# A change to a kernel

A Trainium2 kernel in raw Bass. Each change is traced through the code before it is run; then its result is given, and at the end why.

## The inputs

From the reference program:

~~~python
kernel_name = 'mk_conv_attn_hybrid_d2_conv_nhwc256_r4_e3a4cd'
~~~

The reference program's inputs, by name, type and shape:

~~~text
x: float32 [8, 56, 56, 64]
L0_conv_W1: float32 [32, 64, 4]
L0_conv_B1: float32 [32, 4]
L0_conv_G1: float32 [32, 4]
L0_conv_Be1: float32 [32, 4]
L0_conv_M1: float32 [32, 4]
L0_conv_V1: float32 [32, 4]
L0_conv_W2: float32 [32, 3, 3, 4, 4]
L0_conv_B2: float32 [32, 4]
L0_conv_G2: float32 [32, 4]
L0_conv_Be2: float32 [32, 4]
L0_conv_M2: float32 [32, 4]
L0_conv_V2: float32 [32, 4]
L0_conv_W3: float32 [32, 4, 64]
L0_conv_B3: float32 [32, 64]
L0_conv_G3: float32 [32, 64]
L0_conv_Be3: float32 [32, 64]
L0_conv_M3: float32 [32, 64]
L0_conv_V3: float32 [32, 64]
L1_attn_W_qkv: float32 [192, 64]
L1_attn_W_proj: float32 [64, 64]
L1_attn_b_proj: float32 [64]
L1_attn_temperature: float32 [1]
L1_ffn_W_gat: float32 [64, 16]
L1_ffn_att_src: float32 [4, 4]
L1_ffn_att_dst: float32 [4, 4]
L1_ffn_b_gat: float32 [16]
L1_ffn_ln_gamma: float32 [16]
L1_ffn_ln_beta: float32 [16]
L1_ffn_W1: float32 [4, 64, 128]
L1_ffn_b1: float32 [4, 128]
L1_ffn_W2: float32 [4, 128, 64]
L1_ffn_b2: float32 [4, 64]
L1_ffn_edge_index: int32 [2, 262144]
~~~

## The kernel

This version passes the check below. Parts that the changes do not touch are left out, as marked.

~~~python
from contextlib import ExitStack
import numpy as np
import concourse.bass as bass
from concourse import mybir
F32 = mybir.dt.float32
BF16 = mybir.dt.bfloat16
I32 = mybir.dt.int32
ALU = mybir.AluOpType
ACT = mybir.ActivationFunctionType
AX = mybir.AxisListType
N, H, W, C = 8, 56, 56, 64
PATHS, DP = 32, 4
CHUNKS = PATHS * C // 128
ROWS = 8
TILES = H // ROWS
PIX = ROWS * W
SUB = 4
TOK = PIX // SUB
TOKENS = N * H * W
BN_EPS, LN_EPS = 1e-3, 1e-5
HEADS, HD = 8, 8
HALO = 3
QROWS = QCOLS = 4
QB = QROWS * QCOLS
WIN = QROWS + 2 * HALO
KEYS = WIN * WIN
STRIPS = H // QROWS
BLOCKS = W // QCOLS
SPIX = QROWS * W
FEATURES = QROWS + 16
KROWS = C + FEATURES
PH, PW = H + 2 * HALO, W + 2 * HALO
def ahead(n, t, k):
    return n + (t + k) // TILES, (t + k) % TILES
def wait(eng, semaphore, value):
    if not isinstance(value, int) or value > 0:
        eng.wait_ge(semaphore, value)
class Link:
    def __init__(self, eng, semaphore):
        self.eng, self.semaphore, self.n = eng, semaphore, 0
    def __call__(self, instruction):
        self.n += 1
        instruction.then_inc(self.semaphore, 1)
        self.eng.wait_ge(self.semaphore, self.n)
class Strip:
    def __init__(self, turn, par):
        self.turn, self.par, self.i = turn, par, turn * 2 + par
    def step(self, k):
        return Strip(self.turn + (self.par + k) // 2, (self.par + k) % 2)
def mask_features():
    far = -float(2 ** 100)
    keys = np.zeros((STRIPS, FEATURES, WIN, PW), np.float32)
    for s in range(STRIPS):
        for ky in range(WIN):
            row = QROWS * s + ky - HALO
            for j in range(QROWS):
                if abs(ky - HALO - j) > HALO or not 0 <= row < H:
                    keys[s, j, ky, :] = far
    for x in range(PW):
        near = {c % 16 for c in range(W) if abs(c - (x - HALO)) <= HALO} if 0 <= x - HALO < W else set()
        for j in range(16):
            if j not in near:
# ... lines 63 to 71 stand in the diff
LOW = EF // 128
SRC_BITS = 15
def partition_signs():
    bits = (np.arange(128)[:, None] >> np.arange(8)) & 1
    cols = [bits[:, 0]] + [bits[:, j - 1] ^ bits[:, j] for j in range(1, 7)] + [bits[:, 6]]
    return (1 - 2 * np.stack(cols, axis=1)).astype(np.float32)
EXPERTS, GHEADS = 4, 4
GH = GHEADS * EXPERTS
# ... lines 80 to 82 left out
JC = 7
# ... lines 84 to 86 left out
FC = 128
NFC = EF // FC
HOT = 8
AHEAD = 4
STATE = 2 * GHEADS + GH
# ... lines 92 to 104 left out
class Sort:
# ... lines 106 to 128 left out
    def vector_steps(self, dve, bank):
        now, steps, turns = 0, 0, 0
        out = []
        def one(kind, args, now, steps, turns, half):
            if half == 0:
                wait(dve, self.stepped, steps)
                wait(dve, self.turn_done, turns * self.ROUNDS)
# ... lines 136 to 149 left out
        def copy_back(now, turns, r):
            dve.wait_ge(self.turn_ready, turns * self.ROUNDS + r + 1)
            size = LOW // self.ROUNDS
            dve.tensor_copy(self.buffers[1 - now][:].rearrange("h (p l) -> h l p", l=LOW)[:, r * size:(r + 1) * size, :],
                            bank[:].rearrange("h (l p) -> h l p", p=128)).then_inc(self.turn_done, 1)
# ... lines 155 to 168 left out
        slot, at = 0, {}
# ... lines 170 to 173 left out
    def turn(self, pe, bank, ident, now, steps, turns, r):
        pe.wait_ge(self.stepped, steps)
        wait(pe, self.turn_done, turns * self.ROUNDS + r)
# ... lines 177 to 181 left out
def conv_phase(nc, io, t1_dram, q_dram, kpad_dram, vpad_dram, sorted_dram):
    with ExitStack() as ctx:
        sb = lambda name, shape, dt=F32: ctx.enter_context(nc.sbuf_tensor(name, shape, dt))
        ps = lambda name, shape: ctx.enter_context(nc.psum_tensor(name, shape, F32))
        semaphores = []
        def sem(name):
            semaphores.append(ctx.enter_context(nc.semaphore(name)))
            return semaphores[-1]
        ident = sb("c_ident", [128, 128])
# ... lines 191 to 196 left out
        pair = sb("c_pair", [128, 2])
# ... lines 198 to 222 left out
        t1 = sb("t1", [TOK, TILES, SUB, C])
# ... lines 224 to 249 left out
        const_in = sem("const_in")
# ... lines 251 to 265 left out
        t1_view = t1_dram.rearrange("(n t s p) c -> n t p s c", n=N, t=TILES, s=SUB)
        xc_view = io["x_ch"].rearrange("c n (t q) -> n t c q", t=TILES)
        N_CONST = 13
# ... lines 269 to 277 left out
        with nc.Block() as block:
            @block.sync
            def _(sp):
                loads = [(ident[:], io["ident"]), (pathmask[:], io["pathmask"]), (fold[:], io["fold"]),
# ... lines 282 to 289 left out
                for dst, src in loads:
                    sp.dma_start(dst, src).then_inc(const_in, 16)
# ... lines 292 to 318 left out
                def image(n, last):
                    for t in range(TILES):
                        if not last:
                            sp.wait_ge(u_done, n * TILES + t + 1)
                            load_x(n + 1, t)
                        stores(n, t)
# ... lines 325 to 338 left out
            def _(pe):
# ... lines 340 to 405 left out
                def image(n, first, last):
                    for t in range(TILES):
                        if not (last and t + 3 >= TILES):
                            reduce_1x1(*ahead(n, t, 3))
                        others = {}
                        if not (first and t == 0):
                            others[FOLD_AT] = lambda at=ahead(n, t, -1): to_tokens(*at)
                        if not (first and t <= 1):
                            others[TURN_AT] = lambda at=ahead(n, t, -2): z_to_channels(*at)
                            others[PROJECT_AT] = lambda at=ahead(n, t, -2): project(*at)
                        expand(n, t, [] if last and t + 2 >= TILES else conv3(*ahead(n, t, 2)), others)
# ... lines 417 to 429 left out
            def _(act):
# ... lines 431 to 441 left out
                def h1_relu(n, t):
                    g = n * TILES + t
                    act.wait_ge(a1_ready, g + 1)
                    act.activation(h1[:, ROWS * t + 1:ROWS * (t + 1) + 1, 1:W + 1],
                                   psH1[:, 0:PIX].rearrange("p (y x) -> p y x", x=W),
                                   ACT.Relu, bias=s1[:, 1:2], scale=s1[:, 0:1]).then_inc(h1_done, 1)
                def h2_relu(n, t):
                    act.wait_ge(c_ready, n * TILES + t + 1)
                    act.activation(h2[:, SLOT[t]], psH2[:, 0:PIX], ACT.Relu, bias=s2[:, 1:2], scale=s2[:, 0:1]).then_inc(h2_done, 1)
# ... lines 451 to 464 left out
                def relu(n, t, first):
# ... lines 466 to 468 left out
                    act.activation(t1[:, t], usum[:], ACT.Relu).then_inc(t1_done, 1)
# ... lines 470 to 476 left out
                def qkv(n, t, first):
# ... lines 478 to 488 left out
                    act.activation(v[:, t], psV[0:TOK, 0:SUB * C].rearrange("p (s c) -> p s c", c=C), ACT.Copy).then_inc(v_done, 1)
                def image(n, first, last):
                    for t in range(TILES):
                        if not (last and t + 3 >= TILES):
                            h1_relu(*ahead(n, t, 3))
                        if not (last and t + 1 >= TILES):
                            second_part(*ahead(n, t, 1))
                            store_parts(*ahead(n, t, 1))
                        if not (first and t == 0):
                            relu(*ahead(n, t, -1), first)
                        if not (first and t <= 1):
                            turned(*ahead(n, t, -2))
                        if not (last and t + 1 >= TILES):
                            stack_parts(*ahead(n, t, 1))
                        if not (first and t <= 1):
                            qkv(*ahead(n, t, -2), first)
                        if not (last and t + 2 >= TILES):
                            h2_relu(*ahead(n, t, 2))
                        if not (first and t == 0):
                            layernorm(*ahead(n, t, -1))
# ... lines 509 to 526 left out
            def _(dve):
                dve.wait_ge(const_in, 16 * N_CONST)
# ... lines 529 to 563 left out
                dve.tensor_tensor(w3p[:, 2, :].rearrange("p (a c) -> p a c", a=2), w3r[:], w3p[:, 1, :].rearrange("p (a c) -> p a c", a=2), ALU.subtract).then_inc(weights, 1)
                base = link.n
                LN_STEPS = 6
                def layernorm_ops(n, t):
# ... lines 568 to 575 left out
                    def total():
                        dve.wait_ge(t1_done, g + 1)
                        dve.tensor_reduce(st(0), t1[:, t], AX.X, ALU.add).then_inc(ln_step, 1)
# ... lines 579 to 581 left out
                    def center():
                        dve.wait_ge(ln_step, at(2))
                        dve.tensor_tensor(cen[:], t1[:, t], bc(1), ALU.add).then_inc(ln_step, 1)
                    def square():
                        dve.wait_ge(ln_step, at(3))
                        dve.tensor_tensor(sq[:], cen[:], cen[:], ALU.mult).then_inc(ln_step, 1)
                    def squares():
                        dve.wait_ge(ln_step, at(4))
                        dve.tensor_reduce(st(2), sq[:], AX.X, ALU.add).then_inc(ln_step, 1)
# ... lines 591 to 593 left out
                    def inverse():
                        dve.wait_ge(std_done, g + 1)
                        dve.reciprocal(st(5), st(4)).then_inc(ln_step, 1)
                    def scale():
# ... lines 598 to 610 left out
                def rest(n, t):
                    g = n * TILES + t
                    dve.wait_ge(part_done[0], g + 1)
                    wait(dve, split_done, g)
                    dve.tensor_tensor(h2r[:], h2[:, SLOT[t]], h2p[:, SLOT[t], 0], ALU.subtract).then_inc(rest_done, 1)
                def last_part(n, t):
                    g = n * TILES + t
                    dve.wait_ge(part_done[1], g + 1)
                    dve.tensor_tensor(h2p[:, SLOT[t], 2], h2r[:], h2p[:, SLOT[t], 1], ALU.subtract).then_inc(split_done, 1)
                def tile(n, t, pending):
                    g = n * TILES + t
                    for c in range(CHUNKS):
                        for k, at in enumerate(SORT_SLOTS):
                            if at == c and g * len(SORT_SLOTS) + k in sort_at:
                                sort_at.pop(g * len(SORT_SLOTS) + k)()
                        if g + 1 < N * TILES:
# ... lines 627 to 645 left out
                for n in range(N):
                    for t in range(TILES):
                        tile(n, t, [] if n == 0 and t == 0 else layernorm_ops(*ahead(n, t, -1)))
                for op in layernorm_ops(N - 1, TILES - 1):
# ... lines 650 to 652 left out
        clear(nc, semaphores)
def attention_phase(nc, io, t1_dram, q_dram, kpad_dram, vpad_dram, t2_dram):
    with ExitStack() as ctx:
        sb = lambda name, shape, dt=F32: ctx.enter_context(nc.sbuf_tensor(name, shape, dt))
        sb2 = lambda name, shape: [sb(f"{name}{i}", shape) for i in range(2)]
        ps = lambda name, shape: ctx.enter_context(nc.psum_tensor(name, shape, F32))
        semaphores = []
# ... lines 660 to 748 stand in the diff
                    pool.wait_ge(kq_loaded[par], 48 * (st.turn + 1))
# ... lines 750 to 776 stand in the diff
                def scores(st):
                    i, par = st.i, st.par
# ... lines 779 to 785 stand in the diff
                                          q_exp[par][:, blk].rearrange("k h m -> k (h m)"),
                                          keys[par][:].rearrange("k (y x) -> k y x", x=PW)[:, :, x:x + WIN],
                                          start=True, stop=True)
# ... lines 789 to 796 stand in the diff
                                             prob[par][:, blk * KEYS:(blk + 1) * KEYS], ident[:])
                        m.then_inc(pt_ready, 1)
# ... lines 799 to 902 stand in the diff
    with ExitStack() as ctx:
        sb = lambda name, shape, dt=F32: ctx.enter_context(nc.sbuf_tensor(name, shape, dt))
        sem = lambda name: ctx.enter_context(nc.semaphore(name))
        key = sb("i_key", [128, EF], I32)
        dst = sb("i_dst", [128, EF], I32)
        part_i = sb("i_part", [128, EF], I32)
        dstf = sb("i_dstf", [128, EF])
        out = sb("i_out", [128, NFC, 6, FC])
        first = sb("i_first", [128, 1], I32)
        ends = sb("i_ends", [128, 2])
        const_in = sem("const_in"); step = sem("step"); digits = sem("digits"); limits = sem("limits"); stored = sem("stored")
        chunks = lambda a: a[:].rearrange("p (k f) -> p k f", f=FC)
        with nc.Block() as block:
            @block.sync
            def _(sp):
                sp.dma_start(key[:].bitcast(F32), key_dram).then_inc(const_in, 16)
                sp.wait_ge(digits, 1)
                sp.dma_start(digit_dram.rearrange("k p d f -> p k d f"), out[:, :, 4:6, :]).then_inc(stored, 16)
                sp.dma_start(first_dram, first[:]).then_inc(stored, 16)
# ... lines 922 to 926 left out
            def _(dve):
                done = Link(dve, step)
                dve.wait_ge(const_in, 16)
# ... lines 930 to 934 left out
                dve.tensor_copy(first[:], dst[:, 0:1])
# ... lines 936 to 946 left out
def table_phase(nc, io, t2_dram, z_dram, table_dram, adst_dram):
    with ExitStack() as ctx:
        sb = lambda name, shape, dt=F32: ctx.enter_context(nc.sbuf_tensor(name, shape, dt))
        sb2 = lambda name, shape: [sb(f"{name}{i}", shape) for i in range(2)]
        ps = lambda name, shape: ctx.enter_context(nc.psum_tensor(name, shape, F32))
        sem = lambda name: ctx.enter_context(nc.semaphore(name))
        ident = sb("t_ident", [128, 128])
# ... lines 954 to 956 left out
        t2 = sb2("t_t2", [128, JC, C])
        cen = sb2("t_cen", [128, JC, C])
        sq = sb2("t_sq", [128, JC, C])
        z = sb2("t_z", [128, JC, C])
        stat = sb2("t_stat", [128, 6, JC])
# ... lines 962 to 968 left out
        const_in = sem("const_in"); weights = sem("weights")
        loaded = [sem(f"loaded{i}") for i in range(2)]
        stored = [sem(f"stored{i}") for i in range(2)]
        step = sem("step"); cen_done = sem("cen_done"); sq_done = sem("sq_done"); var_done = sem("var_done")
        std_done = sem("std_done"); inv_done = sem("inv_done"); z_done = sem("z_done")
        zt_ready = sem("zt_ready"); zt_done = sem("zt_done"); row_ready = sem("row_ready"); row_done = sem("row_done")
        t2_view = t2_dram.rearrange("(p k j) c -> k p j c", p=128, j=JC)
# ... lines 976 to 978 left out
        PARTS = [(0, 4), (4, JC)]
# ... lines 980 to 983 left out
        with nc.Block() as block:
            @block.sync
            def _(sp):
                sp.dma_start(ident[:], io["ident"]).then_inc(const_in, 16)
                sp.dma_start(wg[:, 0:GH], io["wgat"]).then_inc(const_in, 16)
                for k, name in enumerate(("att_src", "att_dst")):
                    sp.dma_start(att[:, k, :], io[name].rearrange("(a h) e -> a (h e)", a=1).to_broadcast([C, GH])).then_inc(const_in, 16)
                sp.dma_start(t2[0][:], t2_view[0]).then_inc(loaded[0], 16)
                sp.dma_start(t2[1][:], t2_view[1]).then_inc(loaded[1], 16)
# ... lines 993 to 999 left out
                with sp.Fori(0, NCH // 2 - 1) as turn:
                    for par in range(2):
                        sp.wait_ge(cen_done, turn * 2 + par + 1)
                        sp.dma_start(t2[par][:], t2_view[turn * 2 + par + 2]).then_inc(loaded[par], 16)
# ... lines 1004 to 1009 left out
            def _(dve):
                dve.wait_ge(const_in, 64)
# ... lines 1012 to 1019 left out
                def layernorm(turn, par):
# ... lines 1021 to 1023 left out
                    dve.tensor_reduce(st(0), t2[par][:], AX.X, ALU.add).then_inc(step, 1)
# ... lines 1025 to 1030 left out
                    dve.tensor_reduce(st(2), sq[par][:], AX.X, ALU.add).then_inc(step, 1)
# ... lines 1032 to 1034 left out
                    dve.reciprocal(st(5), st(4)).then_inc(inv_done, 1)
                every_chunk(dve, layernorm)
            @block.gpsimd
            def _(pool):
                def squares_and_scale(turn, par):
# ... lines 1040 to 1042 left out
                    pool.wait_ge(inv_done, k + 1)
# ... lines 1044 to 1079 left out
def edge_phase(nc, io, z_dram, table_dram, adst_dram, digit_dram, edge_dram, node_dram, first_dram, b_dram, state_dram, y_dram):
    with ExitStack() as ctx:
        sb = lambda name, shape, dt=F32: ctx.enter_context(nc.sbuf_tensor(name, shape, dt))
        sb2 = lambda name, shape, dt=F32: [sb(f"{name}{i}", shape, dt) for i in range(2)]
        sem = lambda name: ctx.enter_context(nc.semaphore(name))
# ... lines 1085 to 1098 left out
        row = [sb(f"e_row{i}", [128, FC, ROW]) for i in range(AHEAD)]
# ... lines 1100 to 1103 left out
        part = sb("e_part", [128, FC, GH])
# ... lines 1105 to 1113 left out
        const_in = sem("const_in"); weights_in = sem("weights_in"); zeroed = sem("zeroed"); b_zeroed = sem("b_zeroed"); b_placed = sem("b_placed")
# ... lines 1115 to 1120 left out
        GROUPS = FC // HOT
        b_filled = sem("b_filled"); summed = sem("summed"); leaked = sem("leaked"); maxed = sem("maxed")
# ... lines 1123 to 1132 left out
        with nc.Block() as block:
# ... lines 1134 to 1202 left out
            def _(dve):
# ... lines 1204 to 1239 left out
                def scans(turn, s):
# ... lines 1241 to 1243 left out
                    st, last = state[par], state[1 - par][:, FC - 1, :]
# ... lines 1245 to 1348 left out
def join_phase(nc, io, state_dram, node_dram, first_dram, ends_dram, sums_dram):
    with ExitStack() as ctx:
        sb = lambda name, shape, dt=F32: ctx.enter_context(nc.sbuf_tensor("j_" + name, shape, dt))
        sem = lambda name: ctx.enter_context(nc.semaphore(name))
        ident = sb("ident", [128, 128]); last_pos = sb("last_pos", [128, 1])
# ... lines 1354 to 1366 left out
        sums = sb("sums", [128, 128, STATE])
# ... lines 1368 to 1370 left out
        const_in = sem("const_in"); ix_in = sem("ix_in"); widened = sem("widened"); turned = sem("turned"); step = sem("step")
# ... lines 1372 to 1376 left out
        with nc.Block() as block:
# ... lines 1378 to 1408 left out
            def _(dve):
# ... lines 1410 to 1420 left out
                dve.tensor_copy(wide[:, 3:5, :], ends[:].unsqueeze(2).to_broadcast([128, 2, GH])).then_inc(widened, 1)
# ... lines 1422 to 1455 left out
                dve.tensor_tensor(fdrop[:, 1, :], head_of(0), fixed[:, 0:GHEADS], ALU.subtract).then_inc(fix_limited, 1)
# ... lines 1457 to 1463 left out
            def _(pe):
                pe.wait_ge(const_in, 64)
# ... lines 1466 to 1474 left out
            def _(act):
                act.wait_ge(limited, 1)
                act.activation(weight[:], drop[:], ACT.Exp).then_inc(exped, 1)
                act.wait_ge(fix_limited, 1)
                act.activation(fw[:], fdrop[:], ACT.Exp).then_inc(fix_exped, 1)
def output_phase(nc, io, table_dram, adst_dram, sums_dram, y_dram, t2_dram, out_dram):
    with ExitStack() as ctx:
        sb = lambda name, shape, dt=F32: ctx.enter_context(nc.sbuf_tensor("g_" + name, shape, dt))
        sem = lambda name: ctx.enter_context(nc.semaphore(name))
        SLOTS, NCH = 4, JT // JC
        row = sb("row", [128, JT, ROW]); adst = sb("adst", [128, JT, GHEADS]); sums = sb("sums", [128, JT, STATE])
        consts = sb("consts", [128, 3, GH])
# ... lines 1487 to 1493 left out
        t2 = [sb(f"t2_{i}", [128, JC, C]) for i in range(SLOTS)]
# ... lines 1495 to 1503 left out
        t2_view = t2_dram.rearrange("(p k j) c -> k p j c", p=128, j=JC)
# ... lines 1505 to 1510 left out
        def scale(eng, turn, s):
            k = turn * SLOTS + s
            return eng.tensor_tensor(scaled[s % 2][:].rearrange("p j e c -> p (j e) c"), y[s][:].rearrange("p j e c -> p (j e) c"),
                                     gate[:].rearrange("p j e -> p (j e)")[:, bass.ds(k * (JC * EXPERTS), JC * EXPERTS)]
                                     .unsqueeze(2).to_broadcast([128, JC * EXPERTS, C]), ALU.mult).then_inc(scale_done[s % 2], 1)
        with nc.Block() as block:
            @block.sync
            def _(sp):
                sp.dma_start(row[:], by_token(table_dram)).then_inc(rows_in, 16)
                sp.dma_start(adst[:], by_token(adst_dram)).then_inc(rows_in, 16)
                sp.dma_start(sums[:], by_token(sums_dram)).then_inc(rows_in, 16)
                for k, name in enumerate(("b_gat", "ln_gamma", "ln_beta")):
                    sp.dma_start(consts[:, k, :], io[name].rearrange("(a h) -> a h", a=1).to_broadcast([128, GH])).then_inc(rows_in, 16)
                def load(turn, s):
                    sp.dma_start(y[s][:].rearrange("p j e c -> p j (e c)"), y_view[turn * SLOTS + s]).then_inc(y_in[s], 16)
                    sp.dma_start(t2[s][:], t2_view[turn * SLOTS + s]).then_inc(y_in[s], 16)
# ... lines 1527 to 1540 left out
            def _(dve):
# ... lines 1542 to 1547 left out
                dve.tensor_tensor(drop[:, 1], top[:], score[:], ALU.subtract).then_inc(dropped, 1)
# ... lines 1549 to 1578 left out
                dve.tensor_tensor(rel[:], best[:], along(high[:], EXPERTS), ALU.subtract).then_inc(related, 1)
# ... lines 1580 to 1583 left out
                done(dve.reciprocal(high[:], high[:]))
                dve.tensor_tensor(gate[:], gate[:], along(high[:], EXPERTS), ALU.mult).then_inc(gated, 1)
                dve.wait_ge(gated, 1)
                with dve.Fori(0, NCH // SLOTS) as turn:
                    for s in range(SLOTS):
                        use = turn * (SLOTS // 2) + s // 2
                        if s % 2 == 0:
                            dve.wait_ge(y_in[s], (turn + 1) * 32)
                            dve.wait_ge(mixed, turn * SLOTS + s)
                            scale(dve, turn, s)
                        dve.wait_ge(scale_done[s % 2], use + 1)
                        dve.wait_ge(res_ready[s % 2], use)
                        dve.tensor_reduce(mix[s % 2][:], scaled[s % 2][:].rearrange("p j e c -> p j c e"), AX.X, ALU.add)\
                           .then_inc(mixed, 1)
            @block.gpsimd
            def _(pool):
                pool.wait_ge(gated, 1)
                def add(turn, s):
# ... lines 1602 to 1604 left out
                    pool.tensor_tensor(res[s][:], mix[s % 2][:], t2[s][:], ALU.add).then_inc(res_ready[s % 2], 1)
                with pool.Fori(0, NCH // SLOTS) as turn:
                    for s in range(0, SLOTS, 2):
# ... lines 1608 to 1610 left out
                        scale(pool, turn, s + 1)
# ... lines 1612 to 1614 left out
            def _(act):
                act.wait_ge(dropped, 1)
                act.activation(weight[:], drop[:], ACT.Exp).then_inc(weighed, 1)
# ... lines 1618 to 1620 left out
                act.activation(gate[:], rel[:], ACT.Exp).then_inc(exped, 1)
def host_layout(inputs):
# ... lines 1623 to 1627 left out
    out = {
        "x": f(x),
        "x_ch": f(x.reshape(N, H * W, C).transpose(2, 0, 1)),
# ... lines 1631 to 1634 left out
        "bn3": f(np.stack([conv(k + "3").reshape(CHUNKS, 128).T for k in ("B", "G", "Be", "M", "V")], axis=1)),
        "bn3e": f(np.stack([np.repeat(conv(k + "3"), DP, axis=0) for k in ("G", "V")], axis=1)),
        "wqkv": f(g("L1_attn_W_qkv").T),
        "temperature": f(g("L1_attn_temperature")),
        "ident": np.eye(128, dtype=np.float32),
        "pathmask": np.kron(np.eye(PATHS), np.ones((DP, 1))).astype(np.float32),
        "pair": np.tile(np.kron(np.eye(2), np.ones((DP, 1))), (CHUNKS, 1)).astype(np.float32),
        "fold": np.concatenate([np.eye(C)] * 2).astype(np.float32),
# ... lines 1643 to 1648 stand in the diff
    out["wgat"], out["att_src"], out["att_dst"] = f(ffn("W_gat")), f(ffn("att_src")), f(ffn("att_dst"))
    for name in ("b_gat", "ln_gamma", "ln_beta"):
        out[name] = f(ffn(name))
    out["ffn_w1"] = f(ffn("W1").transpose(1, 0, 2))
    out["ffn_b1"] = f(ffn("b1").T)
    out["ffn_w2"] = f(ffn("W2").transpose(1, 0, 2))
    out["ffn_b2"] = f(ffn("b2").reshape(1, EXPERTS * C))
# ... lines 1656 to 1661 left out
def build_program(nc, io, out):
    dram = lambda name, shape, dt=F32: nc.dram_tensor("scratch_" + name, shape, dt, kind="Internal").ap()
    t1 = dram("t1", [TOKENS, C]); t2 = dram("t2", [TOKENS, C])
    q = dram("q", [C, N, H * W]); kpad = dram("kpad", [C, N, PH, PW]); vpad = dram("vpad", [N, PH, PW, C])
# ... lines 1666 to 1668 left out
    first = dram("first", [128, 1], I32); ends = dram("ends", [128, 2])
    b = dram("b", [EDGES, GHEADS]); state = dram("state", [EDGES, STATE]); sums = dram("sums", [TOKENS, STATE])
    y = dram("y", [TOKENS, EXPERTS * C])
    conv_phase(nc, io, t1, q, kpad, vpad, ordered)
    attention_phase(nc, io, t1, q, kpad, vpad, t2)
    index_phase(nc, io, ordered, digit, edge, first, ends)
    table_phase(nc, io, t2, z, table, adst)
    edge_phase(nc, io, z, table, adst, digit, edge, node, first, b, state, y)
    join_phase(nc, io, state, node, first, ends, sums)
    output_phase(nc, io, table, adst, sums, y, t2, out)
def kernel(**inputs):
# ... lines 1680 to 1682 left out
    arrays, io = {}, {}
    for name, a in host_layout(inputs).items():
        arrays["in_" + name] = a
        io[name] = nc.dram_tensor("in_" + name, a.shape, mybir.dt.from_np(a.dtype), kind="ExternalInput").ap()
    out = nc.dram_tensor("out", [N, H, W, C], F32, kind="ExternalOutput").ap()
# ... lines 1688 to 1690 left out
~~~

## The check

Each version is built for the chip and then run in the instruction-level simulator with its race detector on. The run must end, and the outputs must be finite and agree with the reference within bounds. A version can fail by a data race, a semaphore race, a deadlock, NaN or inf, wrong values, a read of memory that it has not written, or a refusal by the build. The simulator fills memory that was never written with NaN and refuses most reads of bytes that still belong to an earlier tile.

## Change 1, to the kernel above

~~~diff
--- before.py
+++ after.py
@@ -63,9 +63,9 @@
                 keys[:, QROWS + j, :, x] = far
     queries = np.zeros((FEATURES, BLOCKS, HEADS, QROWS, QCOLS), np.float32)
     for j in range(QROWS):
-        queries[j, :, :, j, :] = 1
+        queries[j, :, :, j, :] = -1
     for x in range(W):
-        queries[QROWS + x % 16, x // QCOLS, :, :, x % QCOLS] = 1
+        queries[QROWS + x % 16, x // QCOLS, :, :, x % QCOLS] = -1
     return keys.reshape(STRIPS, FEATURES, WIN * PW), queries.reshape(FEATURES, BLOCKS, HEADS, QB)
 EDGES = 262144
 EF = EDGES // 128
@@ -660,89 +660,95 @@
         def sem(name):
             semaphores.append(ctx.enter_context(nc.semaphore(name)))
             return semaphores[-1]
+        HALF = BLOCKS // 2
+        HPIX = HALF * QB
+        SX = W // 2
         ident = sb("a_ident", [128, 128])
+        spreadmask = sb("a_spreadmask", [C, HEADS])
         headmask = sb("a_headmask", [2 * C, HEADS])
-        wproj = sb("a_wproj", [C, C])
-        bproj = sb("a_bproj", [TOK, C])
+        wproj = sb("a_wproj", [2 * C, C])
+        bproj = sb("a_bproj", [HPIX, C])
         keys = sb2("keys", [KROWS, WIN * PW])
         q = sb2("q", [C, SPIX])
         q_exp = sb2("q_exp", [KROWS, BLOCKS, HEADS, QB])
-        val = sb2("val", [KEYS, BLOCKS, 2 * C])
-        t1 = sb2("t1", [TOK, 2, C])
+        val = sb2("val", [KEYS, BLOCKS, C])
+        t1 = sb2("t1", [HPIX, 2, C])
         prob = sb2("prob", [128, BLOCKS * KEYS])
-        mx = sb2("mx", [128, BLOCKS])
+        low = sb2("low", [128, BLOCKS])
+        sums = sb2("sums", [128, BLOCKS])
+        inv = sb("inv", [128, BLOCKS])
         prob_t = sb("prob_t", [KEYS, BLOCKS, 128])
-        own = sb2("own", [2 * C, 4, HEADS, QB])
-        sums = sb("sums", [2 * C, BLOCKS, QB])
-        inv = sb("inv", [C, BLOCKS, QB])
-        o_ch = sb2("o_ch", [C, SPIX])
-        t2a = sb2("t2a", [TOK, 2, C])
-        t2 = sb2("t2", [TOK, 2, C])
+        own = sb("own", [2 * C, HALF, HEADS, QB])
+        o_ch = sb2("o_ch", [2 * C, HPIX])
+        t2a = sb2("t2a", [HPIX, 2, C])
+        t2 = sb2("t2", [HPIX, 2, C])
         psS = [ps(f"psS{i}", [128, 512]) for i in range(3)]
         psP = [ps(f"psP{i}", [128, 512]) for i in range(2)]
         psO = [ps(f"psO{i}", [128, 512]) for i in range(2)]
         psM = ps("psM", [128, 512])
         BANKS = [(0, 5), (5, 10), (10, 14)]
         GROUPS = [(0, 4), (4, 8), (8, 12), (12, 14)]
+        PARTS = [(0, 4), (4, 7)]
         const_in = sem("const_in")
-        ones_set = sem("ones_set")
         kq_loaded = [sem(f"kq_loaded{i}") for i in range(2)]
         v_loaded = [sem(f"v_loaded{i}") for i in range(2)]
         t1_loaded = [sem(f"t1_loaded{i}") for i in range(2)]
         t2_stored = [sem(f"t2_stored{i}") for i in range(2)]
-        exp_q = sem("exp_q"); s_ready = sem("s_ready"); mx_done = sem("mx_done"); sub_done = sem("sub_done")
-        exp_done = sem("exp_done"); pt_ready = sem("pt_ready"); pt_done = sem("pt_done")
-        pv_ready = sem("pv_ready"); own_done = sem("own_done"); summed = sem("summed"); inv_done = sem("inv_done")
-        o_done = sem("o_done"); pr_ready = sem("pr_ready")
-        t2a_done = sem("t2a_done"); t2_done = sem("t2_done")
-        t1_view = t1_dram.rearrange("(i r p) c -> i p r c", r=2, p=TOK)
-        t2_view = t2_dram.rearrange("(i r p) c -> i p r c", r=2, p=TOK)
-        consts = [(ident[:], "ident"), (headmask[0:C], "headmask"), (headmask[C:2 * C], "headmask"), (wproj[:], "wproj")]
+        exp_q = sem("exp_q"); s_ready = sem("s_ready"); low_done = sem("low_done")
+        exp_done = sem("exp_done"); inv_done = sem("inv_done"); norm_done = sem("norm_done")
+        pt_ready = sem("pt_ready"); pt_done = sem("pt_done")
+        pv_ready = sem("pv_ready"); own_done = sem("own_done"); folded = sem("folded"); o_done = sem("o_done")
+        pr_ready = sem("pr_ready"); t2a_done = sem("t2a_done"); t2_done = sem("t2_done")
+        by_half = lambda a: a.rearrange("(i y r x) c -> i y x r c", y=QROWS, r=2, x=SX)
+        t1_view, t2_view = by_half(t1_dram), by_half(t2_dram)
+        consts = [(ident[:], "ident"), (spreadmask[:], "spreadmask"), (headmask[0:C], "headmask"), (headmask[C:2 * C], "headmask"),
+                  (wproj[0:C], "wproj"), (wproj[C:2 * C], "wproj")]
         N_CONST = len(consts) + 1 + 2
         PAIRS = N * STRIPS // 2
         def windows(n, y):
             row = vpad_dram[n, bass.ds(y, 1)]
             return bass.AP(row.tensor, row.offset, [[C, WIN], [QCOLS * C, BLOCKS], [1, C]])
-        def every_strip(eng, step):
-            step(Strip(0, 0), True, False)
-            step(Strip(0, 1), False, False)
-            with eng.Fori(1, PAIRS - 1) as turn:
-                step(Strip(turn, 0), False, False)
-                step(Strip(turn, 1), False, False)
-            step(Strip(PAIRS - 1, 0), False, False)
-            step(Strip(PAIRS - 1, 1), False, True)
+        def every_strip(step):
+            def pair(turn, first, last):
+                step(Strip(turn, 0), first, last)
+                step(Strip(turn, 1), False, last)
+            return pair
         with nc.Block() as block:
             @block.sync
             def _(sp):
                 for dst, name in consts:
                     sp.dma_start(dst, io[name]).then_inc(const_in, 16)
-                sp.dma_start(bproj[:], io["bproj"].rearrange("(a b) -> a b", a=1).to_broadcast([TOK, C])).then_inc(const_in, 16)
+                sp.dma_start(bproj[:], io["bproj"].rearrange("(a b) -> a b", a=1).to_broadcast([HPIX, C])).then_inc(const_in, 16)
                 for par in range(2):
                     sp.dma_start(q_exp[par][C:KROWS], io["qfeat"]).then_inc(const_in, 16)
-                def loads(n, s, par, i):
+                def load_kq(n, s, par, i):
                     wait(sp, s_ready, 3 * i - 3)
                     sp.dma_start(keys[par][0:C, :],
                                  kpad_dram[:, n, bass.ds(s * QROWS, WIN), :].rearrange("c y x -> c (y x)")).then_inc(kq_loaded[par], 16)
                     sp.dma_start(keys[par][C:KROWS, :], io["kfeat"][bass.ds(s, 1)].rearrange("o f x -> (o f) x")).then_inc(kq_loaded[par], 16)
                     wait(sp, exp_q, i - 1)
                     sp.dma_start(q[par][:], q_dram[:, n, bass.ds(s * SPIX, SPIX)]).then_inc(kq_loaded[par], 16)
-                    wait(sp, pv_ready, 4 * i - 4)
+                def load_val(n, s, par, i):
+                    wait(sp, pv_ready, 2 * i - 2)
                     for ky in range(WIN):
-                        sp.dma_start(val[par][ky * WIN:(ky + 1) * WIN, :, 0:C], windows(n, s * QROWS + ky)).then_inc(v_loaded[par], 16)
-                sp.wait_ge(ones_set, 2)
-                for par in range(2):
-                    loads(0, par, par, par)
-                with sp.Fori(1, STRIPS // 2) as pair:
-                    for par in range(2):
-                        loads(0, pair * 2 + par, par, pair * 2 + par)
+                        sp.dma_start(val[par][ky * WIN:(ky + 1) * WIN], windows(n, s * QROWS + ky)).then_inc(v_loaded[par], 16)
+                def image(n):
+                    first = n * STRIPS
+                    load_kq(n, 0, 0, first)
+                    if not (isinstance(n, int) and n == 0):
+                        load_val(n - 1, STRIPS - 1, 1, first - 1)
+                    load_kq(n, 1, 1, first + 1)
+                    load_val(n, 0, 0, first)
+                    with sp.Fori(1, STRIPS // 2) as pair:
+                        for par in range(2):
+                            load_kq(n, pair * 2 + par, par, first + pair * 2 + par)
+                            load_val(n, pair * 2 + par - 1, 1 - par, first + pair * 2 + par - 1)
+                image(0)
                 with sp.Fori(1, N) as n:
-                    with sp.Fori(0, STRIPS // 2) as pair:
-                        for par in range(2):
-                            loads(n, pair * 2 + par, par, n * STRIPS + pair * 2 + par)
+                    image(n)
+                load_val(N - 1, STRIPS - 1, 1, N * STRIPS - 1)
             @block.gpsimd
             def _(pool):
-                for par in range(2):
-                    pool.memset(val[par][:], 1.0).then_inc(ones_set, 1)
                 pool.wait_ge(const_in, 16 * N_CONST)
                 def spread_q(st):
                     i, par = st.i, st.par
@@ -750,27 +756,35 @@
                     wait(pool, s_ready, 3 * i - 3)
                     pool.tensor_tensor(q_exp[par][0:C],
                                        q[par][:].rearrange("c (b m) -> c b m", m=QB).unsqueeze(2).to_broadcast([C, BLOCKS, HEADS, QB]),
-                                       headmask[0:C].unsqueeze(1).unsqueeze(3).to_broadcast([C, BLOCKS, HEADS, QB]),
+                                       spreadmask[:].unsqueeze(1).unsqueeze(3).to_broadcast([C, BLOCKS, HEADS, QB]),
                                        ALU.mult).then_inc(exp_q, 1)
                 def add_bias(st):
                     i, par = st.i, st.par
                     pool.wait_ge(t2a_done, i + 1)
-                    wait(pool, t2_stored[par], 16 * (st.turn))
-                    pool.tensor_tensor(t2[par][:], t2a[par][:], bproj[:].unsqueeze(1).to_broadcast([TOK, 2, C]), ALU.add)\
+                    wait(pool, t2_stored[par], 32 * (st.turn))
+                    pool.tensor_tensor(t2[par][:], t2a[par][:], bproj[:].unsqueeze(1).to_broadcast([HPIX, 2, C]), ALU.add)\
                         .then_inc(t2_done, 1)
                     pool.wait_ge(t2_done, i + 1)
-                    pool.dma_start(t2_view[i], t2[par][:]).then_inc(t2_stored[par], 16)
+                    for r in range(2):
+                        pool.dma_start(t2_view[i, :, :, r], t2[par][:, r]).then_inc(t2_stored[par], 16)
                 def step(st, first, last):
-                    if not last and not (isinstance(st.turn, int) and st.turn == PAIRS - 1):
-                        spread_q(st.step(2))
+                    if not last:
+                        spread_q(Strip(st.turn + 1, st.par))
                     if not first:
-                        add_bias(st.step(-1))
+                        add_bias(Strip(st.turn - 1, st.par))
+                def pair(turn, first, last):
+                    step(Strip(turn, 0), first, last)
+                    step(Strip(turn, 1), first, last)
                 spread_q(Strip(0, 0))
                 spread_q(Strip(0, 1))
-                every_strip(pool, step)
+                pair(0, True, False)
+                with pool.Fori(1, PAIRS - 1) as turn:
+                    pair(turn, False, False)
+                pair(PAIRS - 1, False, True)
+                add_bias(Strip(PAIRS - 1, 0))
                 add_bias(Strip(PAIRS - 1, 1))
                 for par in range(2):
-                    pool.wait_ge(t2_stored[par], 16 * PAIRS)
+                    pool.wait_ge(t2_stored[par], 32 * PAIRS)
             @block.tensor
             def _(pe):
                 pe.wait_ge(const_in, 16 * N_CONST)
@@ -779,7 +793,7 @@
                     pe.wait_ge(exp_q, i + 1)
                     pe.wait_ge(kq_loaded[par], 48 * (st.turn + 1))
                     for bank, (a, b) in enumerate(BANKS):
-                        wait(pe, sub_done, 3 * i - 3 + bank + 1)
+                        wait(pe, exp_done, 3 * i - 3 + bank + 1)
                         for blk in range(a, b):
                             x = blk * QCOLS
                             m = pe.matmul(psS[bank][:, (blk - a) * KEYS:(blk - a + 1) * KEYS],
@@ -789,8 +803,8 @@
                         m.then_inc(s_ready, 1)
                 def turn_probs(st):
                     i, par = st.i, st.par
+                    pe.wait_ge(norm_done, i + 1)
                     for k, (a, b) in enumerate(GROUPS):
-                        pe.wait_ge(exp_done, 3 * i + (1, 2, 3, 3)[k])
                         wait(pe, pt_done, 4 * i + k - 1)
                         for blk in range(a, b):
                             m = pe.transpose(psP[k % 2][0:KEYS, (blk - a) * 128:(blk - a + 1) * 128],
@@ -799,104 +813,133 @@
                 def weigh_values(st):
                     i, par = st.i, st.par
                     pe.wait_ge(v_loaded[par], 16 * WIN * (st.turn + 1))
-                    for k, (a, b) in enumerate(GROUPS):
-                        pe.wait_ge(pt_done, 4 * i + k + 1)
-                        wait(pe, own_done, 4 * i + k - 1)
-                        for blk in range(a, b):
-                            m = pe.matmul(psO[k % 2][:, (blk - a) * 128:(blk - a + 1) * 128], val[par][:, blk, :],
-                                          prob_t[:, blk, :], start=True, stop=True)
+                    pe.wait_ge(pt_done, 4 * i + 4)
+                    for part, (a, b) in enumerate(PARTS):
+                        wait(pe, own_done, 2 * i - 2 + part + 1)
+                        for half in range(2):
+                            for blk in range(a, b):
+                                m = pe.matmul(psO[part][half * C:(half + 1) * C, (blk - a) * 128:(blk - a + 1) * 128],
+                                              val[par][:, half * HALF + blk, :], prob_t[:, half * HALF + blk, :], start=True, stop=True)
                         m.then_inc(pv_ready, 1)
                 def project(st):
                     i, par = st.i, st.par
                     pe.wait_ge(o_done, i + 1)
                     wait(pe, t2a_done, i)
                     for r in range(2):
-                        m = pe.matmul(psM[0:TOK, SPIX + r * C:SPIX + (r + 1) * C], o_ch[par][:, r * TOK:(r + 1) * TOK], wproj[:],
+                        m = pe.matmul(psM[0:HPIX, r * C:(r + 1) * C], o_ch[par][r * C:(r + 1) * C, :], wproj[r * C:(r + 1) * C, :],
                                       start=True, stop=True)
                     m.then_inc(pr_ready, 1)
                 def step(st, first, last):
                     turn_probs(st)
                     if not last:
-                        scores(st.step(1))
+                        scores(Strip(st.turn + 1, st.par))
                     if not first:
                         project(st.step(-1))
                     weigh_values(st)
+                pair = every_strip(step)
                 scores(Strip(0, 0))
-                every_strip(pe, step)
+                scores(Strip(0, 1))
+                pair(0, True, False)
+                with pe.Fori(1, PAIRS - 1) as turn:
+                    pair(turn, False, False)
+                pair(PAIRS - 1, False, True)
                 project(Strip(PAIRS - 1, 1))
             @block.scalar
             def _(act):
+                act.wait_ge(const_in, 16 * N_CONST)
                 def exponentials(st):
                     i, par = st.i, st.par
+                    wait(act, pt_ready, 4 * i - 4)
                     for bank, (a, b) in enumerate(BANKS):
-                        act.wait_ge(sub_done, 3 * i + bank + 1)
-                        p = prob[par][:, a * KEYS:b * KEYS]
-                        act.activation(p, p, ACT.Exp).then_inc(exp_done, 1)
+                        act.wait_ge(low_done, 3 * i + bank + 1)
+                        for blk in range(a, b):
+                            m = act.activation(prob[par][:, blk * KEYS:(blk + 1) * KEYS],
+                                               psS[bank][:, (blk - a) * KEYS:(blk - a + 1) * KEYS], ACT.Exp,
+                                               bias=low[par][:, blk:blk + 1], scale=-1.0, accum_out=sums[par][:, blk:blk + 1])
+                        m.then_inc(exp_done, 1)
                 def copy_probs(st):
                     i, par = st.i, st.par
                     for k, (a, b) in enumerate(GROUPS):
                         act.wait_ge(pt_ready, 4 * i + k + 1)
                         if k == 0:
-                            wait(act, pv_ready, 4 * i)
+                            wait(act, pv_ready, 2 * i)
                         act.activation(prob_t[:, a:b, :], psP[k % 2][0:KEYS, 0:(b - a) * 128].rearrange("k (b m) -> k b m", m=128),
                                        ACT.Copy).then_inc(pt_done, 1)
                 def load_t1(st):
                     i, par = st.i, st.par
                     wait(act, t2a_done, i - 1)
-                    act.dma_start(t1[par][:], t1_view[i]).then_inc(t1_loaded[par], 16)
+                    for r in range(2):
+                        act.dma_start(t1[par][:, r], t1_view[i, :, :, r]).then_inc(t1_loaded[par], 16)
                 def step(st, first, last):
+                    copy_probs(st)
                     load_t1(st)
-                    copy_probs(st)
                     if not last:
-                        exponentials(st.step(1))
+                        exponentials(Strip(st.turn + 1, st.par))
+                pair = every_strip(step)
                 exponentials(Strip(0, 0))
-                every_strip(act, step)
+                exponentials(Strip(0, 1))
+                pair(0, True, False)
+                with act.Fori(1, PAIRS - 1) as turn:
+                    pair(turn, False, False)
+                pair(PAIRS - 1, False, True)
             @block.vector
             def _(dve):
                 dve.wait_ge(const_in, 16 * N_CONST)
-                def subtract_max(st):
+                def lowest(st):
                     i, par = st.i, st.par
+                    wait(dve, exp_done, 3 * i - 3)
                     for bank, (a, b) in enumerate(BANKS):
                         dve.wait_ge(s_ready, 3 * i + bank + 1)
-                        s = psS[bank][:, 0:(b - a) * KEYS].rearrange("p (b k) -> p b k", k=KEYS)
-                        dve.tensor_reduce(mx[par][:, a:b], s, AX.X, ALU.max).then_inc(mx_done, 1)
-                        dve.wait_ge(mx_done, 3 * i + bank + 1)
-                        dve.tensor_tensor(prob[par][:, a * KEYS:b * KEYS].rearrange("p (b k) -> p b k", k=KEYS), s,
-                                          mx[par][:, a:b].unsqueeze(2).to_broadcast([128, b - a, KEYS]), ALU.subtract)\
-                           .then_inc(sub_done, 1)
+                        dve.tensor_reduce(low[par][:, a:b], psS[bank][:, 0:(b - a) * KEYS].rearrange("p (b k) -> p b k", k=KEYS), AX.X, ALU.min)\
+                           .then_inc(low_done, 1)
+                def normalise(st):
+                    i, par = st.i, st.par
+                    dve.wait_ge(exp_done, 3 * i + 3)
+                    wait(dve, norm_done, i)
+                    dve.reciprocal(inv[:], sums[par][:]).then_inc(inv_done, 1)
+                    dve.wait_ge(inv_done, i + 1)
+                    p = prob[par][:].rearrange("p (b k) -> p b k", k=KEYS)
+                    dve.tensor_tensor(p, p, inv[:].unsqueeze(2).to_broadcast([128, BLOCKS, KEYS]), ALU.mult).then_inc(norm_done, 1)
                 def own_head(st):
                     i, par = st.i, st.par
-                    for k, (a, b) in enumerate(GROUPS):
-                        n = b - a
-                        dve.wait_ge(pv_ready, 4 * i + k + 1)
-                        dve.tensor_tensor(own[k % 2][:, 0:n], psO[k % 2][:, 0:n * 128].rearrange("p (b h m) -> p b h m", h=HEADS, m=QB),
-                                          headmask[:].unsqueeze(1).unsqueeze(3).to_broadcast([2 * C, n, HEADS, QB]),
+                    wait(dve, o_done, i)
+                    for part, (a, b) in enumerate(PARTS):
+                        dve.wait_ge(pv_ready, 2 * i + part + 1)
+                        dve.tensor_tensor(own[:, a:b], psO[part][:, 0:(b - a) * 128].rearrange("c (b h m) -> c b h m", h=HEADS, m=QB),
+                                          headmask[:].unsqueeze(1).unsqueeze(3).to_broadcast([2 * C, b - a, HEADS, QB]),
                                           ALU.mult).then_inc(own_done, 1)
-                        dve.wait_ge(own_done, 4 * i + k + 1)
-                        dve.tensor_reduce(sums[:, a:b, :], own[k % 2][:, 0:n].rearrange("p b h m -> p b m h"), AX.X, ALU.add)\
-                           .then_inc(summed, 1)
-                    dve.wait_ge(summed, 4 * i + 4)
-                    dve.reciprocal(inv[:], sums[C:2 * C]).then_inc(inv_done, 1)
-                    dve.wait_ge(inv_done, i + 1)
+                    dve.wait_ge(own_done, 2 * i + 2)
+                    dve.tensor_tensor(own[:, :, 0:4], own[:, :, 0:4], own[:, :, 4:8], ALU.add).then_inc(folded, 1)
+                    dve.wait_ge(folded, 2 * i + 1)
+                    dve.tensor_tensor(own[:, :, 0:2], own[:, :, 0:2], own[:, :, 2:4], ALU.add).then_inc(folded, 1)
+                    dve.wait_ge(folded, 2 * i + 2)
                     wait(dve, pr_ready, i - 1)
-                    dve.tensor_tensor(o_ch[par][:].rearrange("c (y b x) -> c b y x", y=QROWS, x=QCOLS),
-                                      sums[0:C].rearrange("c b (y x) -> c b y x", x=QCOLS),
-                                      inv[:].rearrange("c b (y x) -> c b y x", x=QCOLS), ALU.mult).then_inc(o_done, 1)
+                    square = lambda h: own[:, :, h].rearrange("c b (y x) -> c b y x", x=QCOLS)
+                    dve.tensor_tensor(o_ch[par][:].rearrange("c (y b x) -> c b y x", y=QROWS, x=QCOLS), square(0), square(1), ALU.add)\
+                       .then_inc(o_done, 1)
                 def residual(st):
                     i, par = st.i, st.par
                     dve.wait_ge(pr_ready, i + 1)
-                    dve.wait_ge(t1_loaded[par], 16 * (st.turn + 1))
+                    dve.wait_ge(t1_loaded[par], 32 * (st.turn + 1))
                     wait(dve, t2_done, i - 1)
-                    dve.tensor_tensor(t2a[par][:], psM[0:TOK, SPIX:SPIX + 2 * C].rearrange("p (r c) -> p r c", c=C), t1[par][:],
+                    dve.tensor_tensor(t2a[par][:], psM[0:HPIX, 0:2 * C].rearrange("p (r c) -> p r c", c=C), t1[par][:],
                                       ALU.add).then_inc(t2a_done, 1)
                 def step(st, first, last):
+                    if not last or st.par == 0:
+                        normalise(st.step(1))
                     if not last:
-                        subtract_max(st.step(1))
+                        lowest(Strip(st.turn + 1, st.par))
                     if not first:
                         residual(st.step(-1))
                     own_head(st)
-                subtract_max(Strip(0, 0))
-                every_strip(dve, step)
+                pair = every_strip(step)
+                lowest(Strip(0, 0))
+                lowest(Strip(0, 1))
+                normalise(Strip(0, 0))
+                pair(0, True, False)
+                with dve.Fori(1, PAIRS - 1) as turn:
+                    pair(turn, False, False)
+                pair(PAIRS - 1, False, True)
                 residual(Strip(PAIRS - 1, 1))
         clear(nc, semaphores)
 def index_phase(nc, io, key_dram, digit_dram, edge_dram, first_dram, ends_dram):
@@ -1643,6 +1686,7 @@
     }
     out["kfeat"], out["qfeat"] = mask_features()
     out["headmask"] = np.kron(np.eye(HEADS), np.ones((HD, 1))).astype(np.float32)
+    out["spreadmask"] = -out["headmask"]
     out["wproj"] = f(g("L1_attn_W_proj").T)
     out["bproj"] = f(g("L1_attn_b_proj"))
     ffn = lambda name: g("L1_ffn_" + name)
~~~

### Trace

**Step 1. Inventory.**
- `mask_features`: the query features become -1.
- Buffers: `spreadmask` is new; `wproj` is doubled onto 128 partitions. `val` loses its ones half and its memset. `mx` becomes `low`. `sums` and `inv` become [128, 14]. `own` is single, and `o_ch` is [128, 112].
- Semaphores: `low_done`, `norm_done` and `folded` are new; `ones_set`, `sub_done`, `mx_done` and `summed` are gone.
- Views: `by_half`; the `t1` and `t2` DMAs split in two (32 per strip).
- sync: `load_kq` and `load_val` are staggered, with `image(n)`.
- gpsimd: spreads one pair ahead, biases one pair behind.
- tensor: scores two strips ahead; P·V into two partition halves; `project` from two partition halves.
- scalar: Exp straight from `psS` with bias, scale and `accum_out`.
- vector: `lowest`, `normalise`, head folding.
- host: `spreadmask`.

**Step 2. Sign.** `spreadmask` is `-headmask` and the features are -1, so `psS` holds the negated score. A masked key gives (-1)(-2^100) = +2^100. `ALU.min` yields -max. `scale=-1.0, bias=low` gives exp(s - max), and a masked key gives 0. Each row's sum is at least 1, so `reciprocal` is finite. The keys stay as they were, and `kfeat` is unchanged. The signs are consistent.

**Step 3. Constants.** `consts` has 6 entries, so `N_CONST` = 9. The DMAs are 6 + 1 + 2 = 9. `out["spreadmask"]` is set in `host_layout`, and `kernel` makes an input from every item. Both halves of `wproj` and `headmask` are loaded. Scalar now waits on `const_in` too.

**Step 4. Is `val` fully written without the memset?** Ten DMAs of 10 partitions cover all 100 partitions, [10, 14, 64] on both sides. PE waits for 160 per turn. Every byte read by `val[par][:, half * HALF + blk, :]` was loaded.

**Step 5. sync order.** Trips: kq0, kq1, val0; kq2, val1, kq3, val2; ...; kq12, val11, kq13, val12. The next image: kq14, val13, kq15, val14. The end: val111. Each strip is loaded once, with parity matching since 14 is even. kq(i) waits for `s_ready` 3i-3, which is scores(i-2), and `exp_q` i-1. val(i) waits for `pv_ready` 2i-2, which is weigh(i-2). Can val(i) block something it needs? weigh(i-2) follows scores(i) on PE, which needs kq(i), issued before. There is no cycle.

**Step 6. Scores, lowest, Exp.** scores(i) waits for `exp_done` 3i-3+bank+1: for i=0 the values are -2, -1, 0 and are skipped; for i=1 they are 1, 2, 3, the banks of Exp(0). lowest(i) waits for `s_ready` per bank, and for `exp_done` 3i-3 before rewriting `low[par]`, last read by Exp(i-2). Exp(i) waits for `low_done` per bank, so VectorE and ScalarE do not read one bank together. It also waits for `pt_ready` 4i-4, the transposes of strip i-2, before rewriting `prob[par]`; the same chain covers `sums[par]`, since `normalise` precedes those transposes. The increment sits on the last block's activation; ScalarE is a strict FIFO in the Trainium skill's PSUM page. How `accum_out` is issued inside the builder is not printed.

**Step 7. Normalise and transposes.** normalise(i) waits for `exp_done` 3i+3 and `norm_done` i, then for `inv_done` i+1 before using `inv`. The multiply is in place at identical addresses. `turn_probs` waits for `norm_done` i+1. `psP` slots wait for `pt_done` 4i+k-1: k=0 gives group 2 of the strip before, k=1 gives group 3. `prob_t` is single; copy group 0 waits for `pv_ready` 2i, all of weigh(i-1). These order correctly.

**Step 8. P·V.** `psO[part][half * C:(half + 1) * C, ...]` takes M=64, N=128, at column tiles 0 and 64, both legal starts. Part 0 uses 512 columns, one bank; part 1 uses 384. The two halves lie in different quadrants, each matmul starts its own group and none accumulates, so `first_mm` clearing does no harm. Column tiles may share a bank over disjoint partitions, and matmuls complete in program order, so `m.then_inc` on the last one covers the part. Reuse waits for `own_done` 2i-2+part+1, the same part of strip i-1.

**Step 9. Folding.** own_head(i) waits for `o_done` i before overwriting `own`. `own_done` 2i+2, `folded` 2i+1 and 2i+2 order the three additions on VectorE. Masking leaves one nonzero head per channel, so 8 to 4 to 2 to 1 is the sum. `o_ch` takes (y b x) of 4·7·4 = 112 and waits for `pr_ready` i-1, project(i-2). Correct.

**Step 10. project.** r=0 reads partitions 0–63 of `o_ch` and `wproj`, r=1 reads 64–127; both copies exist. Output is `psM[0:HPIX, r * C:(r + 1) * C]`, disjoint columns of one bank. Question: do two row tiles write one bank together? The Trainium skill's PSUM page says different row tiles may not access a bank at the same time, and measures an error. Nothing waits between the two matmuls. On silicon this is a genuine hazard. Both belong to one in-order engine and touch different bytes; whether the simulator models overlap of row tiles is not shown. This stays open as the leading risk. Values themselves are right: no accumulation, and the clearing of bits leaves data.

**Step 11. t1 and t2.** `by_half` splits 224 pixels as y=4, r=2, x=28; column y·28+b·4+x of `o_ch` matches. The DMA pairs SBUF [112, 64] with DRAM [4, 28, 64]: 7168 elements each, in the same order, the SBUF side stepping partitions by dim 0 alone. The two outer sizes differ; the DMA page computes k from both sides' dims, so unequal splits are representable. A shape check by the builder is not shown; this is the second risk. `t1_loaded` and `t2_stored` count 32 per turn and the final wait is 32·56. Matching.

**Step 12. Cycles through the later engines.** Pool: spread 2, 3; then from turn 1 spread(4), add_bias(0), spread(5), add_bias(1). add_bias(0) thus follows scores(2), in PE step 0. residual(2), in VectorE step 3, needs `t2_done` 1. scores(2) does not depend on residual(2). Scalar step i waits in `load_t1` for `t2a_done` i-1, residual(i-2), in VectorE step i-1; that needs project(i-2) in PE step i-1, whose scores(i+1) need of Scalar only Exp(i), issued in Scalar step i-2. At i=0 and i=1 that `load_t1` wait is skipped. Last pair: no scores, Exp or `lowest`; `normalise` runs only at parity 0, for strip 111; project(111), residual(111) and add_bias(110), (111) close the run. No deadlock.

**Step 13. Space.** PSUM uses 3+2+2+1 = 8 banks. SBUF shrinks in `val` and `own`, far below the limit.

**Step 14. Weighing.** All counts, orders and values close. Open are the row-tile overlap in `psM` (B, if modelled) and the unequal DMA shapes (H, if refused). The riskiest new access otherwise, Exp reading `psS` while scores run ahead, is closed by `wait(pe, exp_done, 3 * i - 3 + bank + 1)`. The forecast is a pass, with `psM` as the chief doubt.

Verdict before the run: it passes the check (chance of passing: 64 in 100).

### Result

The version failed with a data race.

~~~text
PsumBankConflict: PSUM bank conflict (core 0): PE WRITE(psM) and the earlier PE WRITE(psM) both use PSUM bank 7, partitions 0-31, and nothing orders them: the earlier instruction is PE instruction #2507 and engine PE is only synchronized with PE instructions through #2486. PSUM collision: two Tensor Engine matmuls from different row tiles (stationary operands at SBUF partitions 0 and 64, tiling mode 64x128) write the same PSUM bank quadrant (partitions 0-111 and 0-111) without ordering. The PE array runs different row tiles of one tiling mode concurrently; on trn2 this is NRT error 1004 (PSUM_COLLISION) at 4 or more fp32 columns per matmul and silently wrong sums at 1-2 columns.
Prior Instruction I-11331 :  PE Matmult wait:S[o_done]>=1 out=[dt.float32@psM_set:[[512, 112], [1, 64]]] in=[dt.float32@a_wproj_set:[[64, 64], [1, 64]], dt.float32@o_ch0_set:[[112, 64], [1, 112]]] start_tensor_calc=True stop_tensor_calc=True tile_size=(64, 128) tile_position=(0, 0) 
Current Instruction I-11332 :  PE Matmult out=[dt.float32@psM_set+64:[[512, 112], [1, 64]]] in=[dt.float32@a_wproj_set+4096:[[64, 64], [1, 64]], dt.float32@o_ch0_set+7168:[[112, 64], [1, 112]]] start_tensor_calc=True stop_tensor_calc=True tile_size=(64, 128) tile_position=(64, 0)  update:S[pr_ready]++1
~~~

## Trying a fix

Step 10 named this fault: in `project`, instructions I-11331 and I-11332 run from row tiles (0, 0) and (64, 0) into `psM`, bank 7, with nothing ordering them. A repair must make the second matmul wait for the first's completion; all eight banks are taken.

~~~diff
--- before.py
+++ after.py
@@ -700,4 +700,5 @@
         pv_ready = sem("pv_ready"); own_done = sem("own_done"); folded = sem("folded"); o_done = sem("o_done")
         pr_ready = sem("pr_ready"); t2a_done = sem("t2a_done"); t2_done = sem("t2_done")
+        pr_half = sem("pr_half")
         by_half = lambda a: a.rearrange("(i y r x) c -> i y x r c", y=QROWS, r=2, x=SX)
         t1_view, t2_view = by_half(t1_dram), by_half(t2_dram)
@@ -829,4 +830,7 @@
                         m = pe.matmul(psM[0:HPIX, r * C:(r + 1) * C], o_ch[par][r * C:(r + 1) * C, :], wproj[r * C:(r + 1) * C, :],
                                       start=True, stop=True)
+                        if r == 0:
+                            m.then_inc(pr_half, 1)
+                            pe.wait_ge(pr_half, i + 1)
                     m.then_inc(pr_ready, 1)
                 def step(st, first, last):
~~~

`pr_half` gains one per strip and the wait asks for `i + 1`, so each second matmul follows its own first. `t2a_done` already orders the next strip's first matmul behind `pr_ready`. The wait depends only on a matmul already issued, so it adds no cycle, and `pr_ready` counts stay. `weigh_values` uses column tiles of one row tile. The remaining risk is a later race or wrong value that the early stop hid. Chance of passing: 84 in 100.

The patched version passed the check.

The run confirms that ordering the two `psM` writes satisfies the check; the patched version was not run on a chip. The patch cures the fault: `pr_half` rises on the first matmul's completion, before the second may start. It gives up the overlap of the two projection matmuls. "A repair must make the second matmul wait" is too strong: with both products in one row tile, queue order would do.

## Why change 1 failed

The Trainium skill's PSUM page decides the case: different row tiles may not access one bank at the same time, and software must order them. It measured the collision error at 4 or more fp32 columns per matmul. These write 64, so a chip is exposed to it too.

The unchanged kernel had `o_ch` on C partitions, so both its projection matmuls read from partition 0: one row tile.

The trace in hindsight. Step 10 reached the exact pair, stated the rule, noted that "Nothing waits between the two matmuls" and called it a genuine hazard on silicon. It then softened this with "Both belong to one in-order engine and touch different bytes" and left open whether the simulator models it; step 14 forecast a pass.

The softening is true as a description but protects nothing. The rule goes by bank and quadrant rather than by address, and the measured case is precisely two TensorE writes from different row tiles. The printed slices gave the start partitions, the shared `0:HPIX` and a `for r in range(2)` body with no wait. Step 14's "All counts, orders and values close" was therefore false: the order between these two writes was missing.

Step 8 was right about P·V: its halves differ in column tile and in quadrant.

Step 11's doubt over the split `t1` and `t2` DMAs was no fault for this check: the patched version keeps them unchanged and passes.

To carry over. When a change moves the operands of matmuls to different SBUF partition halves, check whether the resulting row tiles write the same PSUM bank and quadrants with no wait between them. Disjoint columns and one issuing engine do not make that safe.
